# A change to a kernel

A Trainium2 kernel in Tile for eight cores. Each change is traced through the code before it is run; then its result is given, and at the end why.

## The inputs

From the reference program:

~~~python
kernel_name = 'mk_conv_seq_d2_conv_nchw512_r2_0c22c0'
~~~

The reference program's inputs, by name, type and shape, before any split over the cores:

~~~text
x: bfloat16 [4, 256, 32, 32]
L0_conv_Wb: bfloat16 [256, 256]
L0_conv_Wc: bfloat16 [256, 256]
L0_conv_Wd: bfloat16 [256, 256]
L0_conv_gamma: bfloat16 [1]
L1_conv_gamma: bfloat16 [256]
L1_conv_beta: bfloat16 [256]
L1_conv_wq: bfloat16 [256, 256]
L1_conv_bq: bfloat16 [256]
L1_conv_wk: bfloat16 [256, 256]
L1_conv_bk: bfloat16 [256]
L1_conv_wv: bfloat16 [256, 256]
L1_conv_bv: bfloat16 [256]
L1_conv_wp: bfloat16 [256, 256]
L1_conv_bp: bfloat16 [256]
~~~

## The kernel

This version passes the check below. Lines that stand in the diff are not repeated here, as marked.

~~~python
# ... lines 1 to 3 stand in the diff
    get_dma_mask_from_physical,
    logical_to_physical_core_id,
# ... lines 6 to 31 stand in the diff
        wk = es.enter_context(tc.tile_pool(name="wk", bufs=2))
        sm = es.enter_context(tc.tile_pool(name="sm", bufs=4))
        psb = es.enter_context(
            tc.tile_pool(name="psb", bufs=2, space=bass.MemoryType.PSUM)
        )
# ... lines 37 to 44 stand in the diff
            eng.dma_start(
# ... lines 46 to 356 stand in the diff
~~~

## The check

Each version is built for the chip and then run in the instruction-level simulator with its race detector on. The run must end, and the outputs must be finite and agree with the reference within bounds. A version can fail by a data race, a semaphore race, a deadlock, NaN or inf, wrong values, a read of memory that it has not written, or a refusal by the build. The simulator fills memory that was never written with NaN and refuses most reads of bytes that still belong to an earlier tile. Tile gives a tile its slot at its first write; tiles of one tag take their slots in the order in which the code first writes them, while other ready work may be reordered; a deadlock over slots is found when the kernel is built.

## Change 1, to the kernel above

~~~diff
--- before.py
+++ after.py
@@ -1,3 +1,4 @@
+import contextlib
 from concourse import bass, mybir
 from concourse.libnrt import (
     PhysicalAddress,
@@ -6,26 +7,37 @@
 )
 BF = mybir.dt.bfloat16
 F32 = mybir.dt.float32
+I32 = mybir.dt.int32
 ACT = mybir.ActivationFunctionType
 ALU = mybir.AluOpType
 AX = mybir.AxisListType
+ET = mybir.EngineType
 P = 128
 GROUPS = [list(range(8))]
+CHUNKS = [(0, 256), (256, 128), (384, 128)]
+NORM2_MAX = 480.0
 def input_shard_spec():
     return {"x": (("core_a", "core_b"), None, None, None)}
+def _phys(arm, rank):
+    lg = arm.logical - arm.logical % 8 + rank
+    return logical_to_physical_core_id(lg, arm.node_id_4)
 def _route(arm, rank):
-    lg = arm.logical - arm.logical % 8 + rank
-    ph = logical_to_physical_core_id(lg, arm.node_id_4)
+    ph = _phys(arm, rank)
     pa = PhysicalAddress.from_phys(ph, node_id=arm.node_id_4)
     mask = get_dma_mask_from_physical(arm.pa.phys, pa.phys)
     return dict(pid=pa.pnc, routing_id=pa.rid, dma_engine_mask=mask)
+def _incs(arm, ranks):
+    return sum(
+        bin(get_dma_mask_from_physical(_phys(arm, r), arm.pa.phys)).count("1")
+        for r in ranks
+    )
 def kernel(tc, ins, outs):
     nc = tc.nc
     x, out = ins["x"], outs[0]
+    pe, act, dve, pool = nc.tensor, nc.scalar, nc.vector, nc.gpsimd
     Exp = ACT.Exp
     xv = x[0].rearrange("(t p) h w -> p t (h w)", p=P)
     ov = out[:, :, :, :].rearrange("b (t p) h w -> b p t (h w)", p=P)
-    import contextlib
     with contextlib.ExitStack() as es:
         cst = es.enter_context(tc.tile_pool(name="cst", bufs=1))
         big = es.enter_context(tc.tile_pool(name="big", bufs=1))
@@ -37,8 +49,14 @@
         psm = es.enter_context(
             tc.tile_pool(name="psm", bufs=4, space=bass.MemoryType.PSUM)
         )
-        nc.scalar.preload_act_table_set("natural_log_exp_and_others")
-        x1p = big.tile([P, 2, 512], BF, name="x1p")
+        def mm(*a, **k):
+            k.setdefault("skip_group_check", True)
+            return pe.matmul(*a, **k)
+        act.preload_act_table_set("natural_log_exp_and_others")
+        st_p = cst.tile([P, 4], F32, name="st_p")
+        kp = big.tile([P, 2, 512], BF, name="kp")
+        vp = big.tile([P, 4, 4, 65], BF, name="vp")
+        fl8 = cst.tile([1, 8, 1], F32, name="fl8")
         gat = big.tile([P, 8, 2, 512], BF, name="gat")
         def wload(name, eng):
             t = big.tile([P, 2, 256], BF, name="n_" + name)
@@ -46,311 +64,487 @@
                 out=t[:], in_=ins[name][:, :].rearrange("(t p) c -> p t c", p=P)
             )
             return t
-        wb = wload("L0_conv_Wb", nc.scalar)
-        wc = wload("L0_conv_Wc", nc.scalar)
+        wb = wload("L0_conv_Wb", act)
+        wc = wload("L0_conv_Wc", act)
         pid = nc.sync.partition_id()
         own = nc.sync.snap((pid % 2) * 512)
         oth = nc.sync.snap(512 - own)
         xs = big.tile([P, 2, 1024], BF, name="xs")
         nc.sync.dma_start(out=xs[:, :, 0:512], in_=xv[:, :, bass.ds(own, 512)])
+        wd = wload("L0_conv_Wd", act)
         nc.sync.dma_start(out=xs[:, :, 512:1024], in_=xv[:, :, bass.ds(oth, 512)])
-        wd = wload("L0_conv_Wd", nc.scalar)
         wq = wload("L1_conv_wq", nc.sync)
         wkk = wload("L1_conv_wk", nc.sync)
-        wv = wload("L1_conv_wv", nc.scalar)
-        wp = wload("L1_conv_wp", nc.scalar)
+        wv = wload("L1_conv_wv", nc.sync)
+        wp = wload("L1_conv_wp", nc.sync)
         vrow = cst.tile([12, P], BF, name="vrow")
         for i, n in enumerate(["gamma", "beta", "bq", "bk", "bv", "bp"]):
-            nc.sync.dma_start(
+            pool.dma_start(
                 out=vrow[2 * i : 2 * i + 2, :],
                 in_=ins["L1_conv_" + n][:].rearrange("(t p) -> t p", p=P),
             )
         g0b = cst.tile([P, 1], BF, name="g0b")
-        nc.scalar.dma_start(out=g0b[:], in_=ins["L0_conv_gamma"][:].partition_broadcast(P))
-        ident = cst.tile([P, P], BF, name="ident")
-        nc.gpsimd.memset(ident[:], 1.0)
-        nc.gpsimd.affine_select(
-            out=ident[:], in_=ident[:], compare_op=ALU.is_equal, fill=0.0, base=0,
-            pattern=[[-1, P]], channel_multiplier=1,
-        )
-        grp = cst.tile([P, 16, 8], F32, name="grp")
-        nc.gpsimd.memset(grp[:], 0.125)
-        nc.gpsimd.affine_select(
-            out=grp[:], in_=grp[:], compare_op=ALU.is_ge, fill=0.0, base=0,
-            pattern=[[-8, 16], [0, 8]], channel_multiplier=1,
-        )
-        nc.gpsimd.affine_select(
-            out=grp[:], in_=grp[:], compare_op=ALU.is_ge, fill=0.0, base=7,
-            pattern=[[8, 16], [0, 8]], channel_multiplier=-1,
-        )
-        eps = cst.tile([P, 1], F32, name="eps")
-        nc.gpsimd.memset(eps[:], 1e-5)
-        g0 = cst.tile([P, 1], F32, name="g0")
-        nc.vector.tensor_copy(out=g0[:], in_=g0b[:])
-        with tc.collective(
-            replica_groups=GROUPS, shared_outs=[x1p[:], gat[:]], sems=3
-        ) as cc:
-            s_x1, s_g0, s_g1 = cc.sems
-            def wtrans(w, name):
+        pool.dma_start(out=g0b[:], in_=ins["L0_conv_gamma"][:].partition_broadcast(P))
+        with contextlib.ExitStack() as es2:
+            cc = es2.enter_context(
+                tc.collective(
+                    replica_groups=GROUPS,
+                    shared_outs=[st_p[:], kp[:], vp[:], fl8[:], gat[:]],
+                    sems=7 + 2 * len(CHUNKS),
+                )
+            )
+            es2.enter_context(
+                tc.manual_schedule(engines={ET.PE, ET.Activation, ET.DVE, ET.Pool})
+            )
+            s_st, s_k0, s_k1, s_v0, s_v1, s_fl, s_slow = cc.sems[:7]
+            s_g = cc.sems[7:]
+            wz = cst.tile([P, 512], BF, name="wz")
+            dve.memset(wz[:], 0.0)
+            ident = cst.tile([P, P], BF, name="ident")
+            pool.memset(ident[:], 1.0)
+            pool.affine_select(
+                out=ident[:], in_=ident[:], compare_op=ALU.is_equal, fill=0.0, base=0,
+                pattern=[[-1, P]], channel_multiplier=1,
+            )
+            grp = cst.tile([P, 16, 8], F32, name="grp")
+            pool.memset(grp[:], 1.0 / 8192)
+            pool.affine_select(
+                out=grp[:], in_=grp[:], compare_op=ALU.is_ge, fill=0.0, base=0,
+                pattern=[[-8, 16], [0, 8]], channel_multiplier=1,
+            )
+            pool.affine_select(
+                out=grp[:], in_=grp[:], compare_op=ALU.is_ge, fill=0.0, base=7,
+                pattern=[[8, 16], [0, 8]], channel_multiplier=-1,
+            )
+            ind = cst.tile([P, 2, 1], BF, name="ind")
+            pool.memset(ind[:], 0.0)
+            pool.memset(ind[0:64, 0:1, :], 1.0)
+            pool.memset(ind[64:128, 1:2, :], 1.0)
+            eps = cst.tile([P, 1], F32, name="eps")
+            pool.memset(eps[:], 1e-5)
+            ones = cst.tile([P, 1], F32, name="ones")
+            pool.memset(ones[:], 1.0)
+            v = big.tile([P, 4, 4, 65], BF, name="v")
+            pool.memset(v[:, :, :, 64:65], 1.0)
+            wps = psb.tile([P, 512], F32, name="wps", tag="b")
+            for i in range(8):
+                mm(wps[:], wz[:, 0:P], wz[:], start=True, stop=True)
+            def copy(eng, o, i):
+                (act.copy if eng is act else dve.tensor_copy)(out=o, in_=i)
+            def wtrans(w, name, eng):
                 ps = psm.tile([P, 2, 256], BF, name="ps_wt", tag="m")
                 for ot in range(2):
                     for ct in range(2):
-                        nc.tensor.transpose(
+                        pe.transpose(
                             ps[:, ct, ot * P : (ot + 1) * P],
                             w[:, ot, ct * P : (ct + 1) * P],
                             ident[:],
                         )
                 t = big.tile([P, 2, 256], BF, name="t_" + name)
-                nc.vector.tensor_copy(out=t[:], in_=ps[:])
+                copy(eng, t[:], ps[:])
                 return t
             aps = psm.tile([P, 2, 256], F32, name="aps", tag="m")
             for ct in range(2):
                 for ot in range(2):
-                    nc.tensor.matmul(
+                    mm(
                         aps[:, ct, :], wb[:, ot, ct * P : (ct + 1) * P], wc[:, ot, :],
                         start=(ot == 0), stop=(ot == 1),
                     )
             a_sb = big.tile([P, 2, 256], BF, name="a_sb")
-            nc.vector.tensor_copy(out=a_sb[:], in_=aps[:])
-            wdT = wtrans(wd, "wd")
+            dve.tensor_copy(out=a_sb[:, :, 0:P], in_=aps[:, :, 0:P])
+            act.copy(out=a_sb[:, :, P:256], in_=aps[:, :, P:256])
+            wdT = wtrans(wd, "wd", act)
             z = big.tile([P, 2, 512], BF, name="z")
             for mt in range(2):
                 zp = psm.tile([P, 512], F32, name="zp", tag="m")
                 for ct in range(2):
-                    nc.tensor.matmul(
+                    mm(
                         zp[:], a_sb[:, ct, mt * P : (mt + 1) * P], xs[:, ct, 0:512],
                         start=(ct == 0), stop=(ct == 1),
                     )
-                nc.vector.tensor_copy(out=z[:, mt, :], in_=zp[:])
+                copy((dve, act)[mt], z[:, mt, :], zp[:])
             dT = big.tile([P, 8, 256], BF, name="dT")
-            for jp in range(4):
+            def DT(jp, eng):
                 dp = psm.tile([P, 2, 256], F32, name="dp", tag="m")
                 for jj in range(2):
                     j = 2 * jp + jj
                     for ct in range(2):
-                        nc.tensor.matmul(
+                        mm(
                             dp[:, jj, :], xs[:, ct, j * P : (j + 1) * P], wdT[:, ct, :],
                             start=(ct == 0), stop=(ct == 1),
                         )
-                nc.scalar.copy(out=dT[:, 2 * jp : 2 * jp + 2, :], in_=dp[:])
+                copy(eng, dT[:, 2 * jp : 2 * jp + 2, :], dp[:])
+            pbs, pTs, ssums, ats = {}, {}, {}, {}
+            g0 = cst.tile([P, 1], F32, name="g0")
             x1 = big.tile([P, 2, 512], BF, name="x1")
-            for i in range(4):
+            junk = big.tile([P, 2, P], BF, name="junk")
+            sta = cst.tile([P, 4, 4], F32, name="sta")
+            def L0S(i):
                 sp = psb.tile([P, 1024], F32, name="sp", tag="b")
                 for mh in range(2):
                     for ct in range(2):
-                        nc.tensor.matmul(
+                        mm(
                             sp[:, mh * 512 : (mh + 1) * 512],
                             z[:, ct, i * P : (i + 1) * P],
                             xs[:, ct, mh * 512 : (mh + 1) * 512],
                             start=(ct == 0), stop=(ct == 1),
                         )
                 nmx = sm.tile([P, 1], F32, name="nmx")
-                nc.vector.reduce_max(out=nmx[:], in_=sp[:], axis=AX.X, negate=True)
-                pb = wk.tile([P, 1024], BF, name="pb")
-                ssum = sm.tile([P, 1], F32, name="ssum")
-                nc.scalar.activation(
-                    out=pb[:], in_=sp[:], func=Exp, bias=nmx[:], accum_out=ssum[:]
-                )
+                dve.reduce_max(out=nmx[:], in_=sp[:], axis=AX.X, negate=True)
+                pb = pbs[i] = wk.tile([P, 1024], BF, name="pb")
+                ss = ssums[i] = sm.tile([P, 1], F32, name="ssum")
+                act.activation(out=pb[:], in_=sp[:], func=Exp, bias=nmx[:], accum_out=ss[:])
+            def L0T(i):
                 tp = psm.tile([P, 8, P], BF, name="tp", tag="m")
                 for j in range(8):
-                    nc.tensor.transpose(tp[:, j, :], pb[:, j * P : (j + 1) * P], ident[:])
-                pT = wk.tile([P, 8, P], BF, name="pT")
-                nc.vector.tensor_copy(out=pT[:], in_=tp[:])
+                    pe.transpose(tp[:, j, :], pbs[i][:, j * P : (j + 1) * P], ident[:])
+                pT = pTs[i] = wk.tile([P, 8, P], BF, name="pT")
+                act.copy(out=pT[:, 0:4, :], in_=tp[:, 0:4, :])
+                dve.tensor_copy(out=pT[:, 4:8, :], in_=tp[:, 4:8, :])
+            def L0PV(i):
                 up = psm.tile([P, 256], F32, name="up", tag="m")
                 for j in range(8):
-                    nc.tensor.matmul(
-                        up[:], pT[:, j, :], dT[:, j, :], start=(j == 0), stop=(j == 7)
-                    )
+                    mm(up[:], pTs[i][:, j, :], dT[:, j, :], start=(j == 0), stop=(j == 7))
                 rs = sm.tile([P, 1], F32, name="rs")
-                nc.vector.reciprocal(out=rs[:], in_=ssum[:])
-                at = wk.tile([P, 256], BF, name="at")
-                nc.vector.tensor_scalar(
+                dve.reciprocal(out=rs[:], in_=ssums[i][:])
+                at = ats[i] = wk.tile([P, 256], BF, name="at")
+                dve.tensor_scalar(
                     out=at[:], in0=up[:], scalar1=rs[:], scalar2=g0[:],
                     op0=ALU.mult, op1=ALU.mult,
                 )
+            def L0A(i):
                 atp = psm.tile([P, 2, P], BF, name="atp", tag="m")
                 for ct in range(2):
-                    nc.tensor.transpose(atp[:, ct, :], at[:, ct * P : (ct + 1) * P], ident[:])
-                nc.vector.tensor_tensor(
-                    out=x1[:, :, i * P : (i + 1) * P], in0=atp[:],
-                    in1=xs[:, :, i * P : (i + 1) * P], op=ALU.add,
-                )
-            for arm in tc.SwitchCoreId([mybir.EngineType.Pool], n=256):
-                cc.remote_dma(
-                    x1p[:], x1[:], remote_sem=s_x1, **_route(arm, (arm.logical % 8) ^ 1)
-                )
-            cc.wait_inc(s_x1, 16, acquire=[x1p[:]])
-            wqT, wkT, wvT, wpT = (
-                wtrans(w, n) for w, n in ((wq, "wq"), (wkk, "wk"), (wv, "wv"), (wp, "wp"))
-            )
+                    pe.transpose(atp[:, ct, :], ats[i][:, ct * P : (ct + 1) * P], ident[:])
+                n = slice(i * P, (i + 1) * P)
+                for ct in range(2):
+                    dve.scalar_tensor_tensor(
+                        out=x1[:, ct, n], in0=atp[:, ct, :], scalar=1.0, in1=xs[:, ct, n],
+                        op0=ALU.mult, op1=ALU.add, accum_out=sta[:, ct, i : i + 1],
+                    )
+                for ct in range(2):
+                    act.activation(
+                        out=junk[:, ct, :], in_=x1[:, ct, n], func=ACT.Square,
+                        accum_out=sta[:, 2 + ct, i : i + 1],
+                    )
+            DT(0, act)
+            L0S(0)
+            L0S(1)
+            DT(1, act)
+            dve.tensor_copy(out=g0[:], in_=g0b[:])
+            DT(2, act)
+            DT(3, act)
+            L0T(0)
+            L0S(2)
+            L0PV(0)
+            L0T(1)
+            L0A(0)
+            L0S(3)
+            L0PV(1)
+            L0T(2)
+            L0A(1)
+            L0PV(2)
+            L0T(3)
+            L0A(2)
+            L0PV(3)
+            wqT = wtrans(wq, "wq", act)
+            L0A(3)
+            st_o = cst.tile([P, 4], F32, name="st_o")
+            dve.tensor_reduce(out=st_o[:], in_=sta[:], axis=AX.X, op=ALU.add)
+            def send_peer(dst, src, sem):
+                for arm in tc.SwitchCoreId([ET.Pool], n=256):
+                    cc.remote_dma(
+                        dst, src, remote_sem=sem, **_route(arm, (arm.logical % 8) ^ 1)
+                    )
+            send_peer(st_p[:], st_o[:], s_st)
+            wkT = wtrans(wkk, "wk", dve)
             vps = psm.tile([P, 12], BF, name="vps", tag="m")
-            nc.tensor.transpose(vps[:], vrow[:], ident[:12, :12])
+            pe.transpose(vps[:], vrow[:], ident[:12, :12])
             vec = cst.tile([P, 6, 2], F32, name="vec")
-            nc.vector.tensor_copy(out=vec[:].rearrange("p a b -> p (a b)"), in_=vps[:])
+            dve.tensor_copy(out=vec[:].rearrange("p a b -> p (a b)"), in_=vps[:])
+            vecb = cst.tile([P, 6, 2], BF, name="vecb")
+            dve.tensor_copy(out=vecb[:].rearrange("p a b -> p (a b)"), in_=vps[:])
             GA, BE, BQ, BK, BV, BP = range(6)
-            st = cst.tile([P, 2, 2, 6], F32, name="st")
+            wvT = wtrans(wv, "wv", act)
+            wpT = wtrans(wp, "wp", dve)
+            bps = psm.tile([P, 4, 2], F32, name="bps", tag="m")
+            bias = cst.tile([P, 4, 2], F32, name="bias")
+            def fold(slot, w, rhs):
+                for ot in range(2):
+                    for ct in range(2):
+                        mm(
+                            bps[:, slot, ot : ot + 1], w[:, ct, ot * P : (ot + 1) * P],
+                            rhs(ct), start=(ot == 0 and ct == 0), stop=True,
+                        )
+            def be(ct):
+                return vecb[:, BE, ct : ct + 1]
+            for s, w in ((0, wqT), (1, wkT), (2, wvT)):
+                for ot in range(2):
+                    for ct in range(2):
+                        mm(
+                            bps[:, s, ot : ot + 1], w[:, ct, ot * P : (ot + 1) * P], be(ct),
+                            start=(s == 0 and ot == 0 and ct == 0), stop=True,
+                        )
+            dve.tensor_tensor(
+                out=bias[:, 0:3, :], in0=bps[:, 0:3, :], in1=vec[:, BQ : BV + 1, :], op=ALU.add
+            )
+            bvb = cst.tile([P, 2], BF, name="bvb")
+            dve.tensor_copy(out=bvb[:], in_=bias[:, 2, :])
+            gps = psm.tile([P, 4], F32, name="gps", tag="m")
+            grp2 = grp[:].rearrange("p a b -> p (a b)")
+            mm(gps[:], grp2, st_o[:], start=True, stop=False)
+            cc.wait_inc(s_st, 16, acquire=[st_p[:]])
+            mm(gps[:], grp2, st_p[:], start=False, stop=True)
+            gm = cst.tile([P, 4], F32, name="gm")
+            dve.tensor_copy(out=gm[:], in_=gps[:])
+            nvar = cst.tile([P, 2], F32, name="nvar")
             for ct in range(2):
-                nc.vector.bn_stats(out=st[:, ct, 0, :], in_=x1[:, ct, :])
+                dve.scalar_tensor_tensor(
+                    out=nvar[:, ct : ct + 1], in0=gm[:, ct : ct + 1],
+                    scalar=gm[:, ct : ct + 1], in1=gm[:, 2 + ct : 3 + ct],
+                    op0=ALU.mult, op1=ALU.subtract,
+                )
+            lnv = cst.tile([P, 2], F32, name="lnv")
+            act.activation(out=lnv[:], in_=nvar[:], func=ACT.Ln, bias=eps[:], scale=-1.0)
+            rstd = cst.tile([P, 2], F32, name="rstd")
+            act.activation(out=rstd[:], in_=lnv[:], func=Exp, scale=-0.5)
+            ga = cst.tile([P, 2], F32, name="ga")
+            dve.tensor_tensor(out=ga[:], in0=rstd[:], in1=vec[:, GA, :], op=ALU.mult)
+            hn = big.tile([P, 2, 512], BF, name="hn")
             for ct in range(2):
-                nc.vector.bn_stats(out=st[:, ct, 1, :], in_=x1p[:, ct, :])
-            mv = cst.tile([P, 2, 2], F32, name="mv")
-            for ct in range(2):
-                nc.vector.bn_aggr(
-                    out=mv[:, ct, :], in_=st[:, ct, :, :].rearrange("p a b -> p (a b)")
-                )
-            m2 = cst.tile([P, 2], F32, name="m2")
-            nc.vector.tensor_tensor(out=m2[:], in0=mv[:, :, 0], in1=mv[:, :, 0], op=ALU.mult)
-            nc.vector.tensor_tensor(out=mv[:, :, 1], in0=mv[:, :, 1], in1=m2[:], op=ALU.add)
-            gps = psm.tile([P, 2, 2], F32, name="gps", tag="m")
-            nc.tensor.matmul(
-                gps[:].rearrange("p a b -> p (a b)"),
-                grp[:].rearrange("p a b -> p (a b)"),
-                mv[:].rearrange("p a b -> p (a b)"),
-                start=True, stop=True,
-            )
-            gm = cst.tile([P, 2, 2], F32, name="gm")
-            nc.vector.tensor_copy(out=gm[:], in_=gps[:])
-            var = cst.tile([P, 2], F32, name="var")
-            nc.vector.tensor_tensor(out=var[:], in0=gm[:, :, 0], in1=gm[:, :, 0], op=ALU.mult)
-            nc.vector.tensor_tensor(out=var[:], in0=gm[:, :, 1], in1=var[:], op=ALU.subtract)
-            lnv = cst.tile([P, 2], F32, name="lnv")
-            nc.scalar.activation(out=lnv[:], in_=var[:], func=ACT.Ln, bias=eps[:])
-            rstd = cst.tile([P, 2], F32, name="rstd")
-            nc.scalar.activation(out=rstd[:], in_=lnv[:], func=Exp, scale=-0.5)
-            ga = cst.tile([P, 2], F32, name="ga")
-            nc.vector.tensor_tensor(out=ga[:], in0=rstd[:], in1=vec[:, GA, :], op=ALU.mult)
-            gb = cst.tile([P, 2], F32, name="gb")
-            nc.vector.tensor_tensor(out=gb[:], in0=gm[:, :, 0], in1=ga[:], op=ALU.mult)
-            nc.vector.tensor_tensor(out=gb[:], in0=vec[:, BE, :], in1=gb[:], op=ALU.subtract)
-            hn = big.tile([P, 2, 1024], BF, name="hn")
-            for hf, src in ((0, x1), (1, x1p)):
-                for ct in range(2):
-                    nc.vector.tensor_scalar(
-                        out=hn[:, ct, hf * 512 : (hf + 1) * 512], in0=src[:, ct, :],
-                        scalar1=ga[:, ct : ct + 1], scalar2=gb[:, ct : ct + 1],
-                        op0=ALU.mult, op1=ALU.add,
-                    )
+                dve.tensor_scalar(
+                    out=hn[:, ct, :], in0=x1[:, ct, :], scalar1=gm[:, ct : ct + 1],
+                    scalar2=ga[:, ct : ct + 1], op0=ALU.subtract, op1=ALU.mult,
+                )
             q = big.tile([P, 2, 512], BF, name="q")
-            k = big.tile([P, 2, 1024], BF, name="k")
-            v = big.tile([P, 8, 4, 65], BF, name="v")
-            nc.gpsimd.memset(v[:, :, :, 64:65], 1.0)
-            for hp in range(2):
-                for dst, w, b, n0, off in (
-                    (q, wqT, BQ, 0, 0), (k, wkT, BK, 0, 0), (k, wkT, BK, 1, 512)
-                ):
-                    pq = psm.tile([P, 512], F32, name="pq", tag="m")
-                    for ct in range(2):
-                        nc.tensor.matmul(
-                            pq[:], w[:, ct, hp * P : (hp + 1) * P],
-                            hn[:, ct, off : off + 512], start=(ct == 0), stop=(ct == 1),
-                        )
-                    nc.vector.tensor_scalar(
-                        out=dst[:, hp, off : off + 512], in0=pq[:],
-                        scalar1=vec[:, b, hp : hp + 1], scalar2=None, op0=ALU.add,
-                    )
-            for jp in range(4):
+            k = big.tile([P, 2, 512], BF, name="k")
+            def proj(dst, w, b, hp, eng, lo=0, hi=512):
+                pq = psm.tile([P, 512], F32, name="pq", tag="m")
+                for ct in range(2):
+                    mm(
+                        pq[:, lo:hi], w[:, ct, hp * P : (hp + 1) * P], hn[:, ct, lo:hi],
+                        start=(ct == 0), stop=(ct == 1),
+                    )
+                bb = bias[:, b, hp : hp + 1]
+                if eng is act:
+                    act.activation(
+                        out=dst[:, hp, lo:hi], in_=pq[:, lo:hi], func=ACT.Identity, bias=bb
+                    )
+                else:
+                    dve.tensor_scalar(
+                        out=dst[:, hp, lo:hi], in0=pq[:, lo:hi], scalar1=bb, scalar2=None,
+                        op0=ALU.add,
+                    )
+            def vproj(jp):
                 pv = psm.tile([P, 2, 256], F32, name="pv", tag="m")
                 for jj in range(2):
                     j = 2 * jp + jj
                     for ct in range(2):
-                        nc.tensor.matmul(
+                        mm(
                             pv[:, jj, :], hn[:, ct, j * P : (j + 1) * P], wvT[:, ct, :],
                             start=(ct == 0), stop=(ct == 1),
                         )
-                nc.vector.tensor_copy(
+                dve.tensor_copy(
                     out=v[:, 2 * jp : 2 * jp + 2, :, 0:64],
                     in_=pv[:].rearrange("p a (h d) -> p a h d", h=4),
                 )
-            res = big.tile([P, 2, 512], BF, name="res")
+            steps = []
+            for c, (n0, w) in enumerate(CHUNKS):
+                for side in range(2):
+                    for hp in range(2):
+                        nj = 512 // w
+                        for j0 in range(0, 4, nj):
+                            steps.append((c, hp, side, j0, nj))
+            pts = {}
+            def S(t):
+                c, hp, side, j0, nj = steps[t]
+                n0, w = CHUNKS[c]
+                sp = psb.tile([P, 2, nj, w], F32, name="sp2", tag="b")
+                ks = (k, kp)[side]
+                for jj in range(nj):
+                    j = j0 + jj
+                    for h in range(2):
+                        mm(
+                            sp[:, h, jj, :],
+                            ks[64 * h : 64 * h + 64, hp, j * P : (j + 1) * P],
+                            q[64 * h : 64 * h + 64, hp, n0 : n0 + w],
+                            start=True, stop=True,
+                        )
+                pt = pts[t] = wk.tile([P, 2, nj, w], BF, name="pt", tag="pt", bufs=4)
+                act.activation(out=pt[:], in_=sp[:], func=Exp, scale=0.125)
+            accs = {}
+            def PV(t):
+                c, hp, side, j0, nj = steps[t]
+                n0, w = CHUNKS[c]
+                first = t == 0 or steps[t - 1][0] != c
+                last = t + 1 == len(steps) or steps[t + 1][0] != c
+                if first:
+                    for i in range(w // P):
+                        accs[c, i] = psm.tile([P, 4, 65], F32, name="acc", tag="m")
+                vs = (v, vp)[side]
+                for i in range(w // P):
+                    for jj in range(nj):
+                        for h in range(2):
+                            mm(
+                                accs[c, i][:, 2 * hp + h, :],
+                                pts[t][:, h, jj, i * P : (i + 1) * P],
+                                vs[:, j0 + jj, 2 * hp + h, :],
+                                start=(first and jj == 0 and h == 0),
+                                stop=(last and jj == nj - 1 and h == 1),
+                            )
+            at2s, ans = {}, {}
+            def NORM(c, i):
+                acc = accs[c, i]
+                rc = sm.tile([P, 4, 1], F32, name="rc")
+                dve.reciprocal(out=rc[:], in_=acc[:, :, 64:65])
+                an = ans[c, i] = wk.tile([P, 4, 64], BF, name="an")
+                dve.tensor_tensor(
+                    out=an[:], in0=acc[:, :, 0:64],
+                    in1=rc[:].to_broadcast([P, 4, 64]), op=ALU.mult,
+                )
+            def TR(c, i):
+                an = ans[c, i]
+                tp2 = psm.tile([P, 2, P], BF, name="tp2", tag="m")
+                for ct in range(2):
+                    pe.transpose(
+                        tp2[:, ct, :],
+                        an[:].rearrange("p h d -> p (h d)")[:, ct * P : (ct + 1) * P],
+                        ident[:],
+                    )
+                if i == 0:
+                    at2s[c] = wk.tile([P, 2, CHUNKS[c][1]], BF, name="at2")
+                dve.tensor_copy(out=at2s[c][:, :, i * P : (i + 1) * P], in_=tp2[:])
+            rsc = {}
             xb = big.tile([P, 2, 512], F32, name="xb")
-            for ct in range(2):
-                nc.gpsimd.tensor_scalar(
-                    out=xb[:, ct, :], in0=x1[:, ct, :], scalar1=vec[:, BP, ct : ct + 1],
-                    scalar2=None, op0=ALU.add,
-                )
-            for ch in range(2):
-                n0 = ch * 256
-                pts = []
-                for hp in range(2):
-                    pt = wk.tile([P, 4, 2, 2, 256], BF, name="pt", tag="pt%d" % hp)
-                    pts.append(pt)
-                    for jp in range(4):
-                        sp = psb.tile([P, 2, 2, 256], F32, name="sp2", tag="b")
-                        for jj in range(2):
-                            j = 2 * jp + jj
-                            for h in range(2):
-                                nc.tensor.matmul(
-                                    sp[:, h, jj, :],
-                                    k[64 * h : 64 * h + 64, hp, j * P : (j + 1) * P],
-                                    q[64 * h : 64 * h + 64, hp, n0 : n0 + 256],
-                                    start=True, stop=True,
-                                )
-                        nc.scalar.activation(
-                            out=pt[:, jp, :, :, :], in_=sp[:], func=Exp, scale=0.125
-                        )
-                at2 = wk.tile([P, 2, 256], BF, name="at2")
-                for i in range(2):
-                    op = psm.tile([P, 4, 65], F32, name="op", tag="m")
-                    for hd in range(4):
-                        for j in range(8):
-                            nc.tensor.matmul(
-                                op[:, hd, :],
-                                pts[hd // 2][:, j // 2, hd % 2, j % 2, i * P : (i + 1) * P],
-                                v[:, j, hd, :], start=(j == 0), stop=(j == 7),
-                            )
-                    rc = sm.tile([P, 4, 1], F32, name="rc")
-                    nc.vector.reciprocal(out=rc[:], in_=op[:, :, 64:65])
-                    an = wk.tile([P, 4, 64], BF, name="an")
-                    nc.vector.tensor_tensor(
-                        out=an[:], in0=op[:, :, 0:64],
-                        in1=rc[:].to_broadcast([P, 4, 64]), op=ALU.mult,
-                    )
-                    tp2 = psm.tile([P, 2, P], BF, name="tp2", tag="m")
-                    for ct in range(2):
-                        nc.tensor.transpose(
-                            tp2[:, ct, :],
-                            an[:].rearrange("p h d -> p (h d)")[:, ct * P : (ct + 1) * P],
-                            ident[:],
-                        )
-                    for ct in range(2):
-                        nc.vector.tensor_scalar(
-                            out=at2[:, ct, i * P : (i + 1) * P], in0=tp2[:, ct, :],
-                            scalar1=vec[:, BV, ct : ct + 1], scalar2=None, op0=ALU.add,
-                        )
-                rsc = wk.tile([P, 2, 256], BF, name="rsc")
+            def PROJ(c):
+                n0, w = CHUNKS[c]
+                pr = psm.tile([P, 2, w], F32, name="pr", tag="m")
                 for ot in range(2):
-                    pr = psm.tile([P, 256], F32, name="pr", tag="m")
-                    for ct in range(2):
-                        nc.tensor.matmul(
-                            pr[:], wpT[:, ct, ot * P : (ot + 1) * P], at2[:, ct, :],
+                    for ct in range(2):
+                        mm(
+                            pr[:, ot, :], wpT[:, ct, ot * P : (ot + 1) * P], at2s[c][:, ct, :],
                             start=(ct == 0), stop=(ct == 1),
                         )
-                    nc.vector.tensor_tensor(
-                        out=rsc[:, ot, :], in0=pr[:], in1=xb[:, ot, n0 : n0 + 256], op=ALU.add
-                    )
-                sem = (s_g0, s_g1)[ch]
-                for arm in tc.SwitchCoreId([mybir.EngineType.Pool, mybir.EngineType.SP], n=256):
+                r = rsc[c] = big.tile([P, 2, w], BF, name="rsc%d" % c)
+                dve.tensor_tensor(
+                    out=r[:], in0=pr[:], in1=xb[:, :, n0 : n0 + w], op=ALU.add
+                )
+            def SEND(c, sa, sb):
+                n0, w = CHUNKS[c]
+                for arm in tc.SwitchCoreId([ET.Pool, ET.SP], n=256):
                     rank = arm.logical % 8
                     if rank:
-                        for ct in range(2):
-                            cc.remote_dma(
-                                gat[:, rank, ct, n0 : n0 + 256], rsc[:, ct, :],
-                                remote_sem=sem, **_route(arm, 0),
-                            )
+                        cc.remote_dma(
+                            gat[:, rank, :, n0 : n0 + w], rsc[c][:],
+                            remote_sem=(sa if rank < 4 else sb), **_route(arm, 0),
+                        )
                     else:
-                        nc.sync.dma_start(
-                            out=ov[0][:, :, n0 : n0 + 256], in_=rsc[:]
-                        )
-                        tot = sum(
-                            2 * bin(get_dma_mask_from_physical(
-                                logical_to_physical_core_id(arm.logical + r, arm.node_id_4),
-                                arm.pa.phys)).count("1")
-                            for r in range(1, 8)
-                        )
-                        cc.wait_inc(sem, tot, acquire=[gat[:]])
-                        for r in range(1, 8):
-                            o = (r % 2) * 512 + n0
-                            nc.sync.dma_start(
-                                out=ov[r // 2][:, :, o : o + 256],
-                                in_=gat[:, r, :, n0 : n0 + 256],
-                            )
+                        nc.sync.dma_start(out=ov[0][:, :, n0 : n0 + w], in_=rsc[c][:])
+                        for sem, ranks in ((sa, (1, 2, 3)), (sb, (4, 5, 6, 7))):
+                            cc.wait_inc(sem, _incs(arm, ranks), acquire=[gat[:]])
+                            for r in ranks:
+                                o = (r % 2) * 512 + n0
+                                nc.sync.dma_start(
+                                    out=ov[r // 2][:, :, o : o + w],
+                                    in_=gat[:, r, :, n0 : n0 + w],
+                                )
+            proj(q, wqT, 0, 0, dve)
+            proj(k, wkT, 1, 0, act)
+            send_peer(kp[:, 0, :], k[:, 0, :], s_k0)
+            proj(q, wqT, 0, 1, dve)
+            proj(k, wkT, 1, 1, dve)
+            send_peer(kp[:, 1, :], k[:, 1, :], s_k1)
+            S(0)
+            S(1)
+            vproj(0)
+            vproj(1)
+            send_peer(vp[:], v[:], s_v0)
+            S(2)
+            PV(0)
+            for ot in range(2):
+                for ct in range(2):
+                    mm(
+                        bps[:, 3, ot : ot + 1], wpT[:, ct, ot * P : (ot + 1) * P],
+                        bvb[:, ct : ct + 1], start=(ot == 0 and ct == 0), stop=True,
+                    )
+            dve.tensor_tensor(
+                out=bias[:, 3, :], in0=bps[:, 3, :], in1=vec[:, BP, :], op=ALU.add
+            )
+            cc.wait_inc(s_k0, 16, acquire=[kp[:, 0, :]])
+            cc.wait_inc(s_k1, 16, acquire=[kp[:, 1, :]])
+            cc.wait_inc(s_v0, 16, acquire=[vp[:]])
+            for ct in range(2):
+                pool.tensor_scalar(
+                    out=xb[:, ct, :], in0=x1[:, ct, :], scalar1=bias[:, 3, ct : ct + 1],
+                    scalar2=None, op0=ALU.add,
+                )
+            S(3)
+            PV(1)
+            sq = big.tile([P, 2, 2, 512], BF, name="sq")
+            for a, s in ((0, q), (1, k)):
+                for hp in range(2):
+                    pool.tensor_tensor(
+                        out=sq[:, a, hp, :], in0=s[:, hp, :], in1=s[:, hp, :], op=ALU.mult
+                    )
+            last = {}
+            for t, s in enumerate(steps):
+                last[s[0]] = t
+            nt = len(steps)
+            todo = []
+            for t in range(2, nt):
+                if t + 2 < nt:
+                    S(t + 2)
+                PV(t)
+                c = steps[t][0]
+                while todo:
+                    todo.pop(0)()
+                if t == last[c]:
+                    n_i = CHUNKS[c][1] // P
+                    for i in range(n_i):
+                        NORM(c, i)
+                    def fin(c=c, n_i=n_i):
+                        for i in range(n_i):
+                            TR(c, i)
+                        PROJ(c)
+                        SEND(c, s_g[2 * c], s_g[2 * c + 1])
+                    todo.append(fin)
+                if t == 4:
+                    nps = psm.tile([P, 16, 2], F32, name="nps", tag="m")
+                    for a in range(2):
+                        for hp in range(2):
+                            for i in range(4):
+                                mm(
+                                    nps[:, 8 * a + 4 * hp + i, :],
+                                    sq[:, a, hp, i * P : (i + 1) * P],
+                                    ind[:].rearrange("p a b -> p (a b)"),
+                                    start=(a == 0 and hp == 0 and i == 0), stop=True,
+                                )
+                    okt = cst.tile([P, 32], F32, name="okt")
+                    cnt = cst.tile([P, 1], F32, name="cnt")
+                    dve.tensor_scalar(
+                        out=okt[:], in0=nps[:].rearrange("p a b -> p (a b)"),
+                        scalar1=NORM2_MAX, scalar2=0.0, op0=ALU.is_le, op1=ALU.add,
+                        accum_out=cnt[:],
+                    )
+                if t == 6:
+                    cps = psm.tile([1, 1], F32, name="cps", tag="m")
+                    mm(cps[:], cnt[:], ones[:], start=True, stop=True)
+                    fl = cst.tile([1, 1], F32, name="fl")
+                    dve.tensor_copy(out=fl[:], in_=cps[:])
+                    cc.remote_dma_broadcast_einops(
+                        fl8[:], fl[:], remote_sem=s_fl, repeat="R p f -> S p R f"
+                    )
+                    cc.wait_inc(s_fl, 16, acquire=[fl8[:]])
+                if t == 9:
+                    tot = cst.tile([1, 1], F32, name="tot")
+                    dve.tensor_reduce(
+                        out=tot[:], in_=fl8[:].rearrange("p a b -> p (a b)"), axis=AX.X,
+                        op=ALU.add,
+                    )
+                    bad = cst.tile([1, 1], I32, name="bad")
+                    dve.tensor_scalar(
+                        out=bad[:], in0=tot[:], scalar1=float(8 * P * 32), scalar2=None,
+                        op0=ALU.not_equal,
+                    )
+            while todo:
+                todo.pop(0)()
~~~

### Trace

1. Hunks in order.
 - Header: `CHUNKS`, `NORM2_MAX`, `_phys` and `_incs` are added.
 - Collective: `shared_outs` becomes `st_p`, `kp`, `vp`, `fl8`, `gat` with 7 + 2*3 = 13 semaphores, and PE, ACT, DVE and Pool are put under `manual_schedule`.
 - Loads: weights move between queues; `vrow` and `g0b` go to the Pool queue.
 - Layer 0: `L0S/L0T/L0PV/L0A` are interleaved, and sums are taken by `accum_out` into `sta`.
 - Exchange: statistics, then k and v of the own half, replace the x1 exchange.
 - Norm: beta and the biases are folded into `bps`/`bias`.
 - Layer 1: 16 steps over `psb` tag "b", `pt` with `bufs=4`, and `acc` in `psm` tag "m".
 - Flag: `sq`, `nps`, `cps`, `fl8`, `tot`, `bad`.
 - Output: one remote DMA per chunk and rank, with two semaphores per chunk.

2. PSUM space. `psb` has 2 slots of 4096 B, so 4 banks. `psm` has 4 slots of one bank; its largest tiles are `aps`, `dp`, `pv` and `pr` at 2*256*4 = 2048 B, and `tp` at 8*128*2 = 2048 B. The total is exactly 8 banks.

3. Layer 0 slots, `wk` with 2 buffers. `pb` 0 and 1 are written by `L0S(0)`, `L0S(1)`. `L0S(2)` follows `L0T(0)`, the last reader of `pb` 0; `L0S(3)` follows `L0T(1)`. `pT` 2 in `L0T(2)` follows `L0PV(0)`; `pT` 3 follows `L0PV(1)`. `at` 2 in `L0PV(2)` follows `L0A(0)`, and `at` 3 follows `L0A(1)`. With every engine in code order, each slot wait points backward.

4. Do two engines read one PSUM bank in `L0T`? `act.copy(... tp[:, 0:4, :])` and `dve.tensor_copy(... tp[:, 4:8, :])` share a bank, as do the halves of `aps`. The Trainium skill's PSUM page says reads by ScalarE and VectorE in one bank and quadrant collide. Tile's bank tracking serializes two engines on the same bank of one tensor. Manual order fixes sequence; the dependency between accessors of one tile still stands.

5. Statistics. `sta` is [P, stat, i]: columns 0, 1 are sums and 2, 3 squares, each written for i = 0..3. `st_o` reduces over i. `grp` holds 1/8192 = 1/(8 channels * 1024 tokens). `gps` takes `st_o` with start, then `st_p` without it, so the bits are set and it adds. `nvar` = mean*mean - E2, and `scale=-1.0` with `eps` gives ln(var + eps). `rstd` follows. Correct.

6. Folded biases. `hn` = (x1 - mean)*ga. The projections of q and k add W·beta + b through `bias[:, 0:2]`. In `bps` only s=0, ot=0, ct=0 has start; each other column's first write finds a clear bit and overwrites, and its second adds. Slot 3 later sets start again, which clears bits over the whole bank, but slots 0..2 were already read by the `dve.tensor_tensor` into `bias[:, 0:3, :]`. The attention weights sum to one, so Wp·(Wv·beta + bv) + bp can be added through `xb`. Values agree.

7. Can `bps` starve tag "m"? It lives from the fold to the `bias[:, 3, :]` add. Between them come `gps`, four `pq`, two `pv` and, in `PV(0)`, two `acc` tiles. Slots come from a free pool: `gps`, `pq` and `pv` use the other three in turn. At `PV(0)` live tiles are `bps` plus two `acc`, three of four. The fold needs no new slot, then `bps` goes. At t=4 `nps` makes three; at t=6 `cps` likewise. At t=7 both `acc` tiles are normalised. At t=8 `PV(8)` takes one, and `tp2`, `pr` fit. No cycle.

8. Steps by hand. Chunk 0, w=256, nj=2: t=0..3 are side 0 and t=4..7 side 1. Chunk 1 is t=8..11, chunk 2 t=12..15. `S(4)` is the first reader of `kp`, issued in the t=2 trip, after the waits on `s_k0`, `s_k1`, `s_v0`. `PV(4)` is the first reader of `vp`. The peer's `v[:]` includes column 64, set by `pool.memset(v[:, :, :, 64:65], 1.0)`, and both `vproj` calls precede the send. At t, live `pt` tiles are t, t+1, t+2, three of four. At t=14, t+2=16 is not issued.

9. Score banks. `sp2` is [P, 2, nj, w] with nj*w = 512, so h selects the bank. The skill's PSUM page forbids different row tiles in one bank; the 64-row tile h=0 stays in bank 0 and h=1 in bank 1. That closes it.

10. `acc` start flags. First is t=0, 8, 12, with jj=0, h=0; the other three head columns overwrite on clear bits and later adds land on set bits, over both sides. There are 260 fp32 columns in one bank. `PROJ` finishes ot=0 before ot=1 clears the bits, so nothing is lost.

11. Exchange semaphores. Each peer semaphore gets one remote DMA and waits for 16, as `s_x1` did. `s_k0`, `s_k1`, `s_v0`, `s_st` are separate. Pool sends `v` before waiting for the peer's, so two cores cannot block each other. For the gather, one DMA per rank and chunk replaces two, and `_incs` drops the factor 2. `sa` counts ranks 1..3, `sb` ranks 4..7; each is awaited once at its full total, so no mixture of increments can satisfy it early. The wait on `sa` acquires `gat[:]` whole while other ranks may still write, but the following output DMAs read only ranks 1..3.

12. Flag path. `sq` is made by Pool from SBUF. `nps` index 8a+4hp+i reaches 15 of 16. `cnt` and `ones` are fp32 [P, 1]. `fl` is sent by `remote_dma_broadcast_einops`, with a wait for 16. The broadcast's increments per receiver are not printed; 8 senders at 2 each would give 16. All cores reach t=6 without needing another core's later work, so no cycle appears. `bad` is never read, and `s_slow`, `s_v1` are unused; the outputs do not depend on them. The earlier kernel had no norm guard either, so finite inputs give the same exponentials.

13. Engine legality. Pool operands `x1`, `xb`, `q`, `k`, `sq`, `bias` are all SBUF. DVE instructions take at most one PSUM tensor (`atp`, `acc`, `pr`, `bps`). ACT uses Exp, Ln, Square, Identity and Copy. fp32 accumulators are used throughout. The HWDGE loads keep their dtypes.

14. Final gather. `SEND(0)` comes at t=8, after the flag wait at t=6. Rank 0 waits on sends from others that need nothing further from rank 0. `rsc%d` has its own tile per chunk, so no source is overwritten in flight. Output columns 0..255, 256..383, 384..511 cover both halves through `o = (r % 2) * 512 + n0`.

15. Weighing. No fault follows from the printed lines. The riskiest new access is the read of `kp`/`vp` in the side 1 steps, closed by `cc.wait_inc(s_v0, 16, acquire=[vp[:]])` and its two k siblings. The remaining doubt is the broadcast count of 16 and the manual order around the switch blocks. The forecast is a pass.

Verdict before the run: it passes the check (chance of passing: 77 in 100).

### Result

The version was refused by the build.

~~~text
AssertionError: expected contiguous dims after the partition dim: ap=[[8192, 128], [512, 2], [1, 256]]
~~~

## Trying a fix

The assertion wants the dimensions after the partition to be contiguous and prints [[8192, 128], [512, 2], [1, 256]]. A partition pitch of 8192 elements is that of `gat`, 8*2*512, and 256 is the width of chunk 0, so the operand is `gat[:, rank, :, n0 : n0 + w]` in `SEND`. Its two ct rows lie 512 apart and only 256 of each are named. The old code sent one contiguous row per ct; the change joined both rows in one `cc.remote_dma`. With `gat` in SBUF, a repair has to give each `cc.remote_dma` one contiguous run per partition. Laying `gat` out chunk by chunk, 2*w elements from 2*n0, keeps one send and the counts of `_incs`; a ct loop would undo the joining. The gathered reads must use the same layout. `kp[:, 0, :]`, `vp[:]` and `st_p[:]` are already contiguous.

~~~diff
--- before.py
+++ after.py
@@ -58,5 +58,5 @@
         vp = big.tile([P, 4, 4, 65], BF, name="vp")
         fl8 = cst.tile([1, 8, 1], F32, name="fl8")
-        gat = big.tile([P, 8, 2, 512], BF, name="gat")
+        gat = big.tile([P, 8, 1024], BF, name="gat")
         def wload(name, eng):
             t = big.tile([P, 2, 256], BF, name="n_" + name)
@@ -436,5 +436,6 @@
                     if rank:
                         cc.remote_dma(
-                            gat[:, rank, :, n0 : n0 + w], rsc[c][:],
+                            gat[:, rank, 2 * n0 : 2 * (n0 + w)],
+                            rsc[c][:].rearrange("p t n -> p (t n)"),
                             remote_sem=(sa if rank < 4 else sb), **_route(arm, 0),
                         )
@@ -447,5 +448,7 @@
                                 nc.sync.dma_start(
                                     out=ov[r // 2][:, :, o : o + w],
-                                    in_=gat[:, r, :, n0 : n0 + w],
+                                    in_=gat[:, r, 2 * n0 : 2 * (n0 + w)].rearrange(
+                                        "p (t n) -> p t n", t=2
+                                    ),
                                 )
             proj(q, wqT, 0, 0, dve)
~~~

The three chunks occupy elements 0..511, 512..767 and 768..1023 of each rank's row, disjoint and contiguous, and `rsc[c]` is flattened in the same ct-major order that the output reads unfold. The size of `gat` and the number of sends stay the same, so the semaphore totals hold. The layout change itself brings little risk. What remains is a fault behind the refusal, above all in the flag broadcast or in the manual order around the switch arms. Chance of passing: 72 in 100.

The patched version passed the check.

The run confirms that no other refusal or fault lay behind this one in the check; the patched version was not run on a chip. The patch cures the fault for the check. It gives up nothing of the change: one send per rank and chunk, the totals of `_incs` and the two semaphores per chunk stay. The unchanged sends of k, v and the statistics passed as they were, and so did the flag broadcast.

## Why change 1 failed

The rule that decides the case is the message's own: the dims after the partition dim must be contiguous. The pattern that it prints is that of the destination of `cc.remote_dma`; the source `rsc[c][:]` was dense already, so the run does not test the rule on a source. Rank 0's `nc.sync.dma_start` used the same pattern of `gat` before the change and passed, so the rule binds the remote send and not the ordinary DMA. Before the change the loop over `ct` protected these lines, since `gat[:, rank, ct, n0 : n0 + 256]` is a single run per partition.

On a chip. The build refuses this version, so no program exists and nothing reaches a chip.

The trace in hindsight. Step 11 went wrong. "one DMA per rank and chunk replaces two, and `_incs` drops the factor 2" checked the count of increments but never formed the access pattern of the new destination. Step 13 listed the operands of Pool, DVE and ACT and left out those of `cc.remote_dma`. The contiguity rule shows only in the message, but the new shape of the operand stood in the diff and went unchecked.

Steps 11 and 14 also treat `cc.wait_inc` as something Pool or rank 0 waits at. By default it executes nothing itself and gates this core's later accesses to the acquired buffers. The argument about cores blocking each other therefore rested on the wrong mechanism. The open count in step 12 is right: each of eight senders adds 2, giving 16, and the patched version passed with it. Step 2's list of the largest `psm` tiles leaves out `zp` and `pq`, which also take 2048 B; its total of 8 banks stands.

To carry over. When several `cc.remote_dma` sends are merged into one, write out the [step, count] pairs of source and destination and check that everything after the partition dim is one dense run, for each chunk width.
